# A change to a kernel

A Trainium2 kernel in Tile for eight cores. Each change is traced through the code before it is run; then its result is given, and at the end why.

## The inputs

From the reference program:

~~~python
kernel_name = 'mk_macaron_d2_jaxref_r8_a8c8f8'
~~~

The reference program's inputs, by name, type and shape, before any split over the cores:

~~~text
L0_attn_x: bfloat16 [1, 2048, 128]
L0_attn_Wq: bfloat16 [128, 128]
L0_attn_Wk: bfloat16 [128, 128]
L0_attn_Wv: bfloat16 [128, 128]
L0_attn_Wo: bfloat16 [128, 128]
L0_ffn_Wr: bfloat16 [8, 128]
L0_ffn_We: bfloat16 [8, 128, 128]
L1_attn_Wq: bfloat16 [128, 128]
L1_attn_bq: bfloat16 [128]
L1_attn_Wk: bfloat16 [128, 128]
L1_attn_bk: bfloat16 [128]
L1_attn_Wv: bfloat16 [128, 128]
L1_attn_bv: bfloat16 [128]
L1_attn_Wo: bfloat16 [128, 128]
L1_attn_bo: bfloat16 [128]
L1_ffn_Wr: bfloat16 [128, 8]
L1_ffn_br: bfloat16 [8]
L1_ffn_W1: bfloat16 [8, 128, 512]
L1_ffn_b1: bfloat16 [8, 512]
L1_ffn_W2: bfloat16 [8, 512, 128]
L1_ffn_b2: bfloat16 [8, 128]
~~~

## The kernel

This version passes the check below.

~~~python
import concourse.bass as bass
from concourse import mybir
F32 = mybir.dt.float32
BF = mybir.dt.bfloat16
U32 = mybir.dt.uint32
ALU = mybir.AluOpType
AF = mybir.ActivationFunctionType
AX = mybir.AxisListType
GROUPS = [list(range(8))]
E_PE, E_ACT, E_DVE = mybir.EngineType.PE, mybir.EngineType.Activation, mybir.EngineType.DVE
SHARD = ("core_a", "core_b", "hbm")
def input_shard_spec():
    return {"L0_attn_x": (None, SHARD, None)}
def kernel(tc, ins, outs):
    nc = tc.nc
    PE, DVE, ACT, POOL, SP = nc.tensor, nc.vector, nc.scalar, nc.gpsimd, nc.sync
    out = outs[0]
    SYNC = mybir.DependencyInfo(mybir.DependencyClass.Sync, mybir.DependencyReason.DATA)
    ACT.preload_act_table_set("natural_log_exp_and_others")
    pid_pe = PE.partition_id()
    with tc.sbuf_pool(name="sb", bufs=1) as sb, tc.psum_pool(name="ps", bufs=1) as pp:
        BANK = 2048
        uid = [0]
        def T(shape, dt=F32, name=None):
            uid[0] += 1
            n = f"{name or 't'}_{uid[0]}"
            return sb.tile(shape, dt, name=n, tag=n)
        def P(shape, bank, dt=F32, name=None):
            uid[0] += 1
            n = f"{name or 'p'}_{uid[0]}"
            return pp.tile(shape, dt, name=n, tag=n, offset=bank * BANK)
        def table(name, after, before=()):
            i = ACT.preload_act_table_set(name)
            tc.add_manual_dep(i.ins, after.ins.name, SYNC, reason="table order")
            return i
        def load(shape, src, name, eng=SP, dt=BF):
            t = T(shape, dt, name)
            i = eng.dma_start(out=t[:], in_=src)
            return t, i
        xin, _ = load([128, 2, 128], ins["L0_attn_x"].rearrange("o (p c) d -> p (o c) d", c=2), "xin")
        wr0, _ = load([8, 128], ins["L0_ffn_Wr"][:, :], "wr0")
        we, _ = load([128, 8, 128], ins["L0_ffn_We"].rearrange("e d f -> d e f"), "we")
        sq = {}
        for n in ["L0_attn_Wk", "L0_attn_Wv", "L0_attn_Wq", "L0_attn_Wo"]:
            sq[n], _ = load([128, 128], ins[n][:, :], n)
        late = []
        def load_late(shape, src, name):
            t, i = load(shape, src, name)
            late.append(i)
            return t
        for n in ["L1_attn_Wk", "L1_attn_Wv", "L1_attn_Wq", "L1_attn_Wo"]:
            sq[n] = load_late([128, 128], ins[n][:, :], n)
        wr1 = load_late([128, 8], ins["L1_ffn_Wr"][:, :], "wr1")
        w1 = load_late([128, 8, 512], ins["L1_ffn_W1"].rearrange("e d h -> d e h"), "w1")
        cols = T([128, 3], BF, "cols")
        for j, n in enumerate(["L1_attn_bq", "L1_attn_bk", "L1_attn_bv"]):
            late.append(SP.dma_start(out=cols[:, j : j + 1], in_=ins[n].rearrange("(p o) -> p o", o=1)))
        bo_row = load_late([1, 128], ins["L1_attn_bo"].rearrange("(o d) -> o d", o=1), "bo_row")
        br_row = load_late([1, 8], ins["L1_ffn_br"].rearrange("(o d) -> o d", o=1), "br_row")
        b1 = load_late([8, 512], ins["L1_ffn_b1"][:, :], "b1")
        b2 = load_late([8, 128], ins["L1_ffn_b2"][:, :], "b2")
        w2 = T([128, 8, 4, 128], BF, "w2")
        w2_dma = SP.dma_start(out=w2[:], in_=ins["L1_ffn_W2"].rearrange("e (p k) f -> p e k f", k=4))
        dz = T([128, 512], BF, "dz")
        DVE.memset(dz[:], 0.0)
        ident = T([128, 128], BF, "ident")
        DVE.memset(ident[:], 0.0)
        POOL.affine_select(out=ident[:], in_=ident[:], pattern=[[-1, 128]], compare_op=ALU.not_equal, fill=1.0, base=0, channel_multiplier=1)
        iota8 = T([128, 8], F32, "iota8")
        POOL.iota(iota8[:], pattern=[[1, 8]], base=0, channel_multiplier=0, allow_small_or_imprecise_dtypes=True)
        J = T([128, 8, 128], BF, "J")
        DVE.memset(J[:], -1.0)
        for ee in range(8):
            POOL.affine_select(out=J[:, ee], in_=J[:, ee], pattern=[[-1, 128]], compare_op=ALU.not_equal, fill=float(ee), base=0, channel_multiplier=1)
        ones = T([128, 128], BF, "ones")
        DVE.memset(ones[:], 1.0)
        upper = T([128, 128], BF, "upper")
        POOL.memset(upper[:], 0.0)
        POOL.affine_select(out=upper[:], in_=upper[:], pattern=[[-1, 128]], compare_op=ALU.is_ge, fill=1.0, base=0, channel_multiplier=1)
        before = T([8, 8, 128], BF, "before")
        POOL.memset(before[:], 0.0)
        POOL.affine_select(out=before[:], in_=before[:], pattern=[[-1, 8], [0, 128]], compare_op=ALU.is_ge, fill=1.0, base=0, channel_multiplier=1)
        eps5 = T([128, 1], F32, "eps5")
        POOL.memset(eps5[:], 1e-5)
        mhalf = T([128, 2], F32, "mhalf")
        POOL.memset(mhalf[:], -0.5)
        eps6 = T([128, 1], F32, "eps6")
        POOL.memset(eps6[:], 1e-6)
        hm = T([128, 16], F32, "hm")
        POOL.memset(hm[:], 1.0)
        POOL.affine_select(out=hm[:], in_=hm[:], pattern=[[-8, 16]], compare_op=ALU.is_ge, fill=0.0, base=0, channel_multiplier=1)
        POOL.affine_select(out=hm[:], in_=hm[:], pattern=[[8, 16]], compare_op=ALU.is_ge, fill=0.0, base=7, channel_multiplier=-1)
        v9 = T([128, 2, 16, 9], BF, "v9")
        hmb = T([128, 16], BF, "hmb")
        hm4 = T([128, 4], F32, "hm4")
        hv = hm[:].rearrange("p (g j) -> p g j", j=4)
        hs = T([128, 2, 4], F32, "hs")
        v9all = T([128, 8, 2, 16, 9], BF, "v9all")
        def more_constants(after):
            ops = [POOL.memset(v9[:], 1.0), POOL.tensor_copy(hmb[:], hm[:])]
            ops.append(POOL.tensor_tensor(out=hs[:], in0=hv[:, 0:2], in1=hv[:, 2:4], op=ALU.add))
            ops.append(POOL.tensor_tensor(out=hm4[:], in0=hs[:, 0], in1=hs[:, 1], op=ALU.add))
            for i in range(8):
                ops.append(POOL.memset(v9all[:, i], 1.0))
            for i in ops:
                tc.add_manual_dep(i.ins, after.ins.name, SYNC, reason="after the first exchange")
        x = T([128, 2, 128], F32, "x")
        pw = P([128, 8], 7, BF, "pw")
        PE.transpose(pw[:], wr0[:], ident[0:8, 0:8])
        wr0T = T([128, 8], BF, "wr0T")
        ACT.copy(wr0T[:], pw[:])
        def transposed(names, bank, after=None):
            pw = P([128, 4, 128], bank, BF, "pw")
            for j, n in enumerate(names):
                i = PE.transpose(pw[:, j, :], sq[n][:], ident[:])
                if after is not None:
                    tc.add_manual_dep(i.ins, after.ins.name, SYNC, reason="off the critical path")
            t = T([128, 4, 128], BF, "wT")
            ACT.copy(t[:], pw[:])
            return t
        def b3(ap, n):
            return ap.unsqueeze(2).to_broadcast([ap.shape[0], ap.shape[1], n])
        io28 = iota8[:].unsqueeze(1).to_broadcast([128, 2, 8])
        def warm(k, lhsT, bank):
            t = P([128, 512], bank, F32, "warm")
            for _ in range(k):
                PE.matmul(t[:], lhsT, dz[:], start=True, stop=True)
        class Norm:
            def __init__(self, xt, cs=(0, 1), bank=6):
                self.xt, self.cs, self.bank = xt, cs, bank
                self.a, self.b = cs[0], cs[-1] + 1
                st = T([128, 2, 6], F32, "st")
                self.mv = T([128, 2, 2], F32, "mv")
                for c in cs:
                    DVE.bn_stats(st[:, c, :], xt[:, c, :])
                for c in cs:
                    DVE.bn_aggr(self.mv[:, c, :], st[:, c, :])
            def centred(self):
                self.xc = T([128, 2, 128], BF, "xc")
                self.xcT = T([128, 2, 128], BF, "xcT")
                pt = P([128, 2, 128], self.bank, BF, "pt")
                for c in self.cs:
                    DVE.tensor_scalar(self.xc[:, c, :], self.xt[:, c, :], self.mv[:, c, 0:1], None, ALU.subtract)
                    PE.transpose(pt[:, c, :], self.xc[:, c, :], ident[:])
                DVE.tensor_copy(self.xcT[:, self.a : self.b], pt[:, self.a : self.b])
                return self
            def rstd(self):
                ln = T([128, 2], F32, "ln")
                self.rs = T([128, 2], F32, "rs")
                s = slice(self.a, self.b)
                ACT.activation(ln[:, s], self.mv[:, s, 1], AF.Ln, bias=eps5[:])
                self.rs_op = ACT.activation(self.rs[:, s], ln[:, s], AF.Exp, scale=-0.5)
                return self
            def rstd_pool(self):
                ve = T([128, 2], F32, "ve")
                self.rs = T([128, 2], F32, "rs")
                s = slice(self.a, self.b)
                DVE.tensor_single_scalar(ve[:, s], self.mv[:, s, 1], 1e-5, ALU.add)
                POOL.tensor_tensor(out=self.rs[:, s], in0=ve[:, s], in1=mhalf[:, s], op=ALU.pow)
                return self
            def scaled(self):
                self.xn = T([128, 2, 128], BF, "xn")
                for c in self.cs:
                    DVE.tensor_scalar(self.xn[:, c, :], self.xt[:, c, :], self.mv[:, c, 0:1], self.rs[:, c : c + 1], ALU.subtract, ALU.mult)
                return self
            def transposes(self, bank):
                self.pt2 = P([128, 2, 128], bank, BF, "pt")
                for c in self.cs:
                    PE.transpose(self.pt2[:, c, :], self.xn[:, c, :], ident[:])
                return self
            def scaledT(self, bank):
                self.transposes(bank)
                self.xnT = T([128, 2, 128], BF, "xnT")
                DVE.tensor_copy(self.xnT[:, self.a : self.b], self.pt2[:, self.a : self.b])
                return self
        def moe0(xt, w0, extra):
            n = Norm(xt)
            warm(w0, dz[:, 0:128], 5)
            n.rstd()
            n.centred()
            warm(1, n.xc[:, 0, :], 5)
            lg = P([128, 2, 8], 7, F32, "lg")
            for c in range(2):
                PE.matmul(lg[:, c, :], n.xcT[:, c, :], wr0T[:], start=True, stop=True)
            ys = T([128, 2, 8, 128], BF, "ys")
            def experts(c, hf):
                y = P([128, 4, 128], 2 * c + hf, F32, "y")
                PE.matmul(y[:], n.xcT[:, c, :], we[:, 4 * hf : 4 * hf + 4, :], start=True, stop=True)
                ACT.copy(ys[:, c, 4 * hf : 4 * hf + 4, :], y[:])
            experts(0, 0)
            experts(0, 1)
            m8 = T([128, 2, 8], F32, "m8")
            ix = T([128, 2, 8], U32, "ix")
            for c in range(2):
                DVE.max(m8[:, c, :], lg[:, c, :])
            for c in range(2):
                DVE.max_index(ix[:, c, :], m8[:, c, :], lg[:, c, :])
            eq = T([128, 2, 2, 8], BF, "eq")
            for k in range(2):
                DVE.tensor_tensor(out=eq[:, :, k, :], in0=io28, in1=b3(ix[:, :, k], 8), op=ALU.is_equal)
            pc = P([1, 8], 7, F32, "pc")
            for j in range(4):
                PE.matmul(pc[:], ones[:, 0:1], eq[:, j % 2, j // 2, :], start=j == 0, stop=j == 3)
            experts(1, 0)
            ixf = T([128, 2, 2], F32, "ixf")
            d = T([128, 2], F32, "d")
            DVE.tensor_tensor(out=d[:], in0=m8[:, :, 1], in1=m8[:, :, 0], op=ALU.subtract)
            DVE.tensor_copy(ixf[:], ix[:, :, 0:2])
            DVE.tensor_tensor(out=d[:], in0=d[:], in1=n.rs[:], op=ALU.mult)
            e = T([128, 2], F32, "e")
            ACT.activation(e[:], d[:], AF.Exp)
            D = T([128, 2, 2, 8, 128], BF, "D")
            DVE.tensor_scalar(D[:, 0, 0], J[:], ixf[:, 0, 0:1], None, ALU.is_equal)
            cnt = T([1, 8], BF, "cnt")
            DVE.tensor_copy(cnt[:], pc[:])
            allc = T([8, 8], BF, "allc")
            with tc.collective(replica_groups=GROUPS, shared_outs=[allc[:]], sems=1) as cc:
                inc = cc.remote_dma_broadcast_einops(allc[:], cnt[:], remote_sem=cc.sems[0], repeat="R p e -> S (R p) e")
                cc.wait_inc(cc.sems[0], inc, acquire=[allc[:]])
            s = T([128, 2], F32, "s")
            ga = T([128, 2, 2], F32, "ga")
            g = T([128, 4, 8], F32, "g")
            DVE.tensor_scalar(s[:], e[:], 2.0, 2.0, ALU.mult, ALU.add)
            DVE.tensor_scalar(D[:, 0, 1], J[:], ixf[:, 0, 1:2], None, ALU.is_equal)
            DVE.reciprocal(s[:], s[:])
            DVE.tensor_scalar(D[:, 1, 0], J[:], ixf[:, 1, 0:1], None, ALU.is_equal)
            DVE.tensor_tensor(out=ga[:, :, 0], in0=s[:], in1=n.rs[:], op=ALU.mult)
            DVE.tensor_scalar(D[:, 1, 1], J[:], ixf[:, 1, 1:2], None, ALU.is_equal)
            DVE.tensor_tensor(out=ga[:, :, 1], in0=ga[:, :, 0], in1=e[:], op=ALU.mult)
            DVE.tensor_tensor(out=g[:], in0=eq[:].rearrange("p c k e -> p (c k) e"), in1=b3(ga[:].rearrange("p c k -> p (c k)"), 8), op=ALU.mult)
            experts(1, 1)
            pos = P([128, 2, 8], 4, F32, "pos")
            for c in range(2):
                for j in range(4):
                    PE.matmul(pos[:, c, :], upper[:], eq[:, j // 2, j % 2, :], start=c + j == 0, stop=False, skip_group_check=True)
                if c == 1:
                    for k in range(2):
                        PE.matmul(pos[:, 1, :], ident[:], eq[:, 0, k, :], start=False, stop=False, skip_group_check=True)
            sel = [P([128, 2, 128], 6 + c, F32, "sel") for c in range(2)]
            def choose(c, k):
                for ee in range(8):
                    PE.matmul(sel[c][:, k, :], D[:, c, k, ee, :], ys[:, c, ee, :], start=ee + k == 0, stop=ee == 7, skip_group_check=True)
            choose(0, 0)
            choose(0, 1)
            choose(1, 0)
            for c in range(2):
                PE.matmul(pos[:, c, :], before[:, bass.ds(pid_pe, 1), :], allc[:], start=False, stop=True, skip_group_check=True)
            choose(1, 1)
            extra(n)
            gk = T([128, 2, 2, 8], F32, "gk")
            gv = g[:].rearrange("p (c k) e -> p c k e", k=2)
            for k in range(2):
                fin = DVE.scalar_tensor_tensor(out=gk[:, :, k], in0=pos[:], scalar=769.0, in1=gv[:, :, k], op0=ALU.is_lt, op1=ALU.mult)
            gs = T([128, 2, 2], F32, "gs")
            DVE.tensor_reduce(gs[:], gk[:], axis=AX.X, op=ALU.add)
            for k in range(2):
                for c in range(2):
                    DVE.scalar_tensor_tensor(out=x[:, c, :], in0=sel[c][:, k, :], scalar=gs[:, c, k : k + 1], in1=(xt if k == 0 else x)[:, c, :], op0=ALU.mult, op1=ALU.add)
            return fin
        def linattn(xt, w):
            n = Norm(xt)
            warm(3, dz[:, 0:128], 0)
            n.rstd().centred()
            warm(1, n.xc[:, 0, :], 0)
            pka = P([128, 2, 128], 5, F32, "pka")
            pkb = P([128, 2, 128], 4, F32, "pkb")
            pv = P([128, 2, 128], 3, F32, "pv")
            for c in range(2):
                PE.matmul(pka[:, c, :], n.xcT[:, c, :], w[:, 0, :], start=True, stop=True)
            for c in range(2):
                PE.matmul(pkb[:, c, :], n.xcT[:, c, :], w[:, 0, :], start=True, stop=True)
            for c in range(2):
                PE.matmul(pv[:, c, :], n.xcT[:, c, :], w[:, 1, :], start=True, stop=True)
            n.scaled().transposes(6)
            warm(3, n.xc[:, 0, :], 0)
            ek = T([128, 2, 128], F32, "ek")
            rk = T([128, 2, 128], F32, "rk")
            kf = T([128, 2, 128], BF, "kf")
            for c in range(2):
                ACT.activation(ek[:, c], pka[:, c], AF.Exp, scale=n.rs[:, c : c + 1])
                DVE.tensor_scalar(rk[:, c], pkb[:, c], n.rs[:, c : c + 1], 0.0, ALU.mult, ALU.max)
            for c in range(2):
                ACT.mul(v9[:, c, :, 0:8], pv[:, c].rearrange("p (h m) -> p h m", m=8), n.rs[:, c : c + 1])
            DVE.scalar_tensor_tensor(out=kf[:], in0=rk[:], scalar=1.0, in1=ek[:], op0=ALU.add, op1=ALU.min)
            pkk = P([128, 16, 9], 7, F32, "pkk")
            for c in range(2):
                PE.matmul(pkk[:], kf[:, c, :], v9[:, c, :, :], start=c == 0, stop=c == 1)
            n.xnT = T([128, 2, 128], BF, "xnT")
            DVE.tensor_copy(n.xnT[:], n.pt2[:])
            pqa = P([128, 256], 2, F32, "pqa")
            pqb = P([128, 256], 1, F32, "pqb")
            PE.matmul(pqa[:], w[:, 2, :], n.xnT[:], start=True, stop=True)
            PE.matmul(pqb[:], w[:, 2, :], n.xnT[:], start=True, stop=True)
            warm(4, n.xc[:, 0, :], 0)
            tm = T([128, 16, 9], F32, "tm")
            DVE.tensor_tensor(out=tm[:], in0=pkk[:], in1=b3(hm[:], 9), op=ALU.mult)
            kvc = T([128, 9], F32, "kvc")
            DVE.tensor_reduce(kvc[:], tm[:].rearrange("p h m -> p m h"), axis=AX.X, op=ALU.add)
            allk = T([128, 8, 9], F32, "allk")
            with tc.collective(replica_groups=GROUPS, shared_outs=[allk[:]], sems=1) as cc:
                inc = cc.remote_dma_broadcast_einops(allk[:], kvc[:], remote_sem=cc.sems[0], repeat="R p e -> S p R e")
                cc.wait_inc(cc.sems[0], inc, acquire=[allk[:]])
            eq = T([128, 256], F32, "eq")
            rq = T([128, 256], F32, "rq")
            qf = T([128, 256], BF, "qf")
            ACT.activation(eq[:], pqa[:], AF.Exp)
            DVE.tensor_single_scalar(rq[:], pqb[:], 0.0, ALU.max)
            DVE.scalar_tensor_tensor(out=qf[:], in0=rq[:], scalar=1.0, in1=eq[:], op0=ALU.add, op1=ALU.min)
            kvs = T([128, 9], F32, "kvs")
            got = DVE.tensor_reduce(kvs[:], allk[:].rearrange("p r m -> p m r"), axis=AX.X, op=ALU.add)
            ksb = T([128, 16, 8], BF, "ksb")
            DVE.tensor_scalar(ksb[:], b3(hm[:], 8), kvs[:, 8:9], None, ALU.mult)
            kvb = T([128, 16, 8], BF, "kvb")
            DVE.tensor_tensor(out=kvb[:], in0=b3(hm[:], 8), in1=kvs[:, 0:8].unsqueeze(1).to_broadcast([128, 16, 8]), op=ALU.mult)
            pd = P([128, 256], 5, F32, "pd")
            PE.matmul(pd[:], ksb[:], qf[:], start=True, stop=True)
            pn = P([128, 256], 4, F32, "pn")
            PE.matmul(pn[:], kvb[:], qf[:], start=True, stop=True)
            warm(3, ksb[:].rearrange("p h m -> p (h m)"), 0)
            den = T([128, 256], F32, "den")
            ACT.activation(den[:], pd[:], AF.Ln, bias=eps6[:])
            rden = T([128, 256], F32, "rden")
            at = T([128, 2, 128], BF, "at")
            po = [P([128, 128], 2 + c, F32, "po") for c in range(2)]
            for c in range(2):
                cs = slice(128 * c, 128 * c + 128)
                ACT.activation(rden[:, cs], den[:, cs], AF.Exp, scale=-1.0)
                DVE.tensor_tensor(out=at[:, c, :], in0=pn[:, cs], in1=rden[:, cs], op=ALU.mult)
                PE.matmul(po[c][:], at[:, c, :], w[:, 3, :], start=True, stop=True)
            for c in range(2):
                DVE.tensor_tensor(out=xt[:, c, :], in0=po[c][:], in1=xt[:, c, :], op=ALU.add)
            return got
        w1v = w1[:].rearrange("d e (p k) -> d e k p", k=4)
        b1v = b1[:].rearrange("e (p k) -> e k p", k=4)
        class Moe1:
            def __init__(self, xt, c):
                self.xt, self.c = xt, c
                self.D = T([128, 8, 128], BF, "D1")
                self.xm = T([128, 8, 128], BF, "xm")
                self.ys = T([128, 8, 128], BF, "ys1")
            def copy(self, eng, o, i):
                if eng == "A":
                    ACT.copy(o, i)
                else:
                    DVE.tensor_copy(o, i)
            def logits(self, n, bank):
                c = self.c
                self.n = n
                self.pl = P([128, 8], bank, F32, "pl")
                PE.matmul(self.pl[:], n.xcT[:, c, :], wr1[:], start=True, stop=True)
                self.lg = T([128, 8], F32, "lg1")
                DVE.scalar_tensor_tensor(out=self.lg[:], in0=self.pl[:], scalar=n.rs[:, c : c + 1], in1=brb[:], op0=ALU.mult, op1=ALU.add)
            def top1(self):
                self.m8 = T([128, 8], F32, "m8")
                DVE.max(self.m8[:], self.lg[:])
            def top1_index(self):
                self.ix = T([128, 8], U32, "ix")
                DVE.max_index(self.ix[:], self.m8[:], self.lg[:])
            def top1_float(self):
                self.ixf = T([128, 1], F32, "ixf")
                DVE.tensor_copy(self.ixf[:], self.ix[:, 0:1])
            def select(self, j):
                DVE.tensor_scalar(self.D[:, 4 * j : 4 * j + 4], J[:, 4 * j : 4 * j + 4], self.ixf[:], None, ALU.is_equal)
            def onehot(self):
                self.Mb = T([128, 8], BF, "Mb")
                DVE.tensor_scalar(self.Mb[:], iota8[:], self.ixf[:], None, ALU.is_equal)
            def onehotT(self, bank, eng):
                pmt = P([8, 128], bank, F32, "pmt")
                PE.matmul(pmt[:], self.Mb[:], ident[:], start=True, stop=True)
                self.MT = T([8, 128], BF, "MT")
                self.copy(eng, self.MT[:], pmt[:])
            def mask(self, j, bank, eng):
                pm = P([128, 4, 128], bank, F32, "pm")
                PE.matmul(pm[:], self.n.xn[:, self.c, :], self.D[:, 4 * j : 4 * j + 4, :], start=True, stop=True)
                self.copy(eng, self.xm[:, 4 * j : 4 * j + 4, :], pm[:])
            def up(self, bank, experts):
                if experts[0] == 0:
                    self.ph = P([128, 4, 128], bank, F32, "ph")
                for ee in experts:
                    for k in range(4):
                        PE.matmul(self.ph[:, k], w1v[:, ee, k, :], self.xm[:, ee], start=ee + k == 0, stop=False, skip_group_check=True)
            def up_bias(self):
                for k in range(4):
                    PE.matmul(self.ph[:, k], b1v[:, k, :], self.MT[:], start=False, stop=True, skip_group_check=True)
            def act(self):
                self.h = T([128, 4, 128], BF, "h")
                return ACT.activation(self.h[:], self.ph[:], AF.Gelu)
            def down(self, lo, hi, bank, eng):
                y = P([128, hi - lo, 128], bank, F32, "y1")
                for k in range(4):
                    PE.matmul(y[:], self.h[:, k, :], w2[:, lo:hi, k, :], start=k == 0, stop=k == 3)
                return lambda: self.copy(eng, self.ys[:, lo:hi, :], y[:])
            def combine(self, bank, o):
                pc = P([128, 128], bank, F32, "pcomb")
                PE.matmul(pc[:], self.MT[:], b2[:], start=True, stop=False)
                for ee in range(8):
                    PE.matmul(pc[:], self.D[:, ee, :], self.ys[:, ee, :], start=False, stop=ee == 7)
                DVE.scalar_tensor_tensor(out=o, in0=pc[:], scalar=0.5, in1=self.xt[:, self.c, :], op0=ALU.mult, op1=ALU.add)
        kT = None
        cst = {}
        def transposed(names, bank):
            pw = P([128, 4, 128], bank, BF, "pw")
            for j, n in enumerate(names):
                PE.transpose(pw[:, j, :], sq[n][:], ident[:])
            t = T([128, 4, 128], BF, "wT")
            ACT.copy(t[:], pw[:])
            return t
        def extra_a(n):
            cst["wA"] = transposed(["L0_attn_Wk", "L0_attn_Wv", "L0_attn_Wq", "L0_attn_Wo"], 5)
        def extra_b(n):
            cst["wB"] = transposed(["L1_attn_Wk", "L1_attn_Wv", "L1_attn_Wq", "L1_attn_Wo"], 5)
        with tc.manual_schedule(engines={E_PE, E_ACT, E_DVE}):
            fin = moe0(xin, 6, extra_a)
            more_constants(fin)
            for i in late:
                tc.add_manual_dep(i.ins, fin.ins.name, SYNC, reason="after the first exchange")
            got = linattn(x, cst["wA"])
            tc.add_manual_dep(w2_dma.ins, got.ins.name, SYNC, reason="after the second exchange")
            moe0(x, 3, extra_b)
        wB = cst["wB"]
        pb = P([128, 2, 128], 5, F32, "pb")
        PE.matmul(pb[0:1, 0, :], cols[:, 2:3], wB[:, 3, :], start=True, stop=True)
        PE.matmul(pb[:, 1, 0:8], ones[0:1, :], br_row[:], start=True, stop=True)
        brow = T([1, 128], BF, "brow")
        bvo = T([1, 128], F32, "bvo")
        colf = T([128, 2], F32, "colf")
        brb = T([128, 8], F32, "brb")
        bqm = T([128, 4], F32, "bqm")
        def small_constants():
            DVE.tensor_tensor(out=brow[:], in0=bvo[:], in1=bo_row[:], op=ALU.add)
            DVE.tensor_copy(colf[:], cols[:, 0:2])
            DVE.tensor_scalar(bqm[:], hm4[:], colf[:, 0:1], None, ALU.mult)
        kT = T([128, 8, 2, 128], BF, "kT")
        qb = T([128, 2, 128], BF, "qb")
        qm = T([128, 2, 4, 128], BF, "qm")
        xall = [None, None]
        an = [T([128, 16, 8], BF, "an") for _ in range(2)]
        kmx = T([16, 2, 4], F32, "kmx")
        qmx = T([16, 2], F32, "qmx")
        xo = T([128, 2, 128], BF, "xo")
        def keys(c, slots, src):
            pk = P([128, 2, 2, 128], 7, F32, "pk")
            m = len(slots)
            for j, i in enumerate(slots):
                PE.matmul(pk[:, 0, j, :], wB[:, 0, :], src(i), start=True, stop=True)
            for j, i in enumerate(slots):
                PE.matmul(pk[:, 1, j, :], src(i), wB[:, 1, :], start=True, stop=True)
            i = slots[0]
            DVE.tensor_scalar(kT[:, i : i + m, c, :], pk[:, 0, 0:m], colf[:, 1:2], None, ALU.add)
            return lambda: DVE.tensor_copy(v9all[:, i : i + m, c, :, 0:8], pk[:, 1, 0:m].rearrange("p i (h m) -> p i h m", m=8))
        def more_keys(c, slots):
            keys(c, slots, lambda i: xall[c][:, bass.ds((pid_pe + i) % 8, 1), :])()
        def send(n, c):
            xa = T([128, 8, 128], BF, "xall")
            with tc.collective(replica_groups=GROUPS, shared_outs=[xa[:]], sems=1) as cc:
                inc = cc.remote_dma_broadcast_einops(xa[:], n.xnT[:, c, :], remote_sem=cc.sems[0], repeat="R p e -> S p R e")
                cc.wait_inc(cc.sems[0], inc, acquire=[xa[:]])
            xall[c] = xa
        def queries(n, c, bank, bank2):
            pq = P([128, 128], bank, F32, "pq1")
            PE.matmul(pq[:], wB[:, 2, :], n.xnT[:, c, :], start=True, stop=True)
            if bank2 is not None:
                pa = P([128, 128], bank2, F32, "pq2")
                PE.matmul(pa[:], wB[:, 2, :], n.xnT[:, c, :], start=True, stop=True)
                for j in (2, 3):
                    ACT.activation(qm[:, c, j, :], pa[:], AF.Identity, bias=bqm[:, j : j + 1], scale=hm4[:, j : j + 1])
            DVE.tensor_scalar(qb[:, c], pq[:], colf[:, 0:1], None, ALU.add)
            for j in range(2 if bank2 is not None else 4):
                DVE.tensor_scalar(qm[:, c, j, :], qb[:, c], hm4[:, j : j + 1], None, ALU.mult)
        entries = [(hf, c, i, hq) for hf in range(2) for c in range(2) for i in range(8) for hq in range(4)]
        units = [(entries[0:3], 0), (entries[3:4], 3)]
        nbank = 0
        for lo, hi in ((4, 64), (64, 128)):
            for j in range(lo, hi, 3):
                units.append((entries[j : min(j + 3, hi)], nbank))
                nbank = 3 - nbank
        lastA = [u for u, (es_, _) in enumerate(units) if es_[0][0] == 0][-1]
        po = [P([128, 16, 9], 6, F32, "po"), None]
        ess = {}
        started = [False, False]
        def scores(u):
            ent, b0 = units[u]
            m = len(ent)
            pS = P([128, m, 4, 128], b0, F32, "pS")
            for j, (hf, c, i, hq) in enumerate(ent):
                r = slice(32 * hq, 32 * hq + 32)
                PE.matmul(pS[:, j], kT[r, i, c, :], qm[r, hf, :, :], start=True, stop=True)
            es = sb.tile([128, 3, 4, 128], BF, name=f"es_{u}", tag="es", bufs=4)
            ess[u] = es
            return ACT.activation(es[:, 0:m], pS[:], AF.Exp, scale=8.0 ** -0.5)
        def av(u):
            es = ess.pop(u)
            for j, (hf, c, i, hq) in enumerate(units[u][0]):
                for h4 in range(4):
                    hh = 4 * hq + h4
                    PE.matmul(po[hf][:, hh, :], es[:, j, h4, :], v9all[:, i, c, hh, :],
                              start=not started[hf], stop=(i == 7 and c == 1), skip_group_check=True)
                    started[hf] = True
        def squares(src, n):
            t = T([128, n], BF, "sq")
            DVE.tensor_tensor(out=t[:], in0=src, in1=src, op=ALU.mult)
            return t
        def sums(t, n, dst):
            ps = P([16, n], 7, F32, "psq")
            PE.matmul(ps[:], hmb[:], t[:], start=True, stop=True)
            DVE.tensor_reduce(dst, ps[:], axis=AX.X, op=ALU.max)
        def divide(hf, p):
            rd = T([128, 16], F32, "rd")
            DVE.reciprocal(rd[:], p[:, :, 8])
            DVE.tensor_tensor(out=an[hf][:], in0=p[:, :, 0:8], in1=b3(rd[:], 8), op=ALU.mult)
        ef = T([128, 16, 128], BF, "ef")
        eT = T([128, 16, 128], BF, "eT")
        mx = T([128, 1], F32, "mx")
        mx4 = T([128, 4], F32, "mx4")
        qh = T([128, 128], BF, "qh")
        acc = T([128, 16, 9], F32, "acc")
        def true_max(hf):
            ks = kT[:].rearrange("p i c t -> p (i c t)")
            with tc.For_i(0, 16) as j:
                hh = bass.ds(j, 1)
                DVE.tensor_scalar(qh[:], qb[:, hf], hm[:, hh], None, ALU.mult)
                for b in range(4):
                    pS = P([128, 512], 6, F32, "pF")
                    PE.matmul(pS[:], qh[:], ks[:, 512 * b : 512 * b + 512], start=True, stop=True)
                    DVE.tensor_reduce(mx4[:, b : b + 1], pS[:], axis=AX.X, op=ALU.max)
                DVE.tensor_reduce(mx[:], mx4[:], axis=AX.X, op=ALU.max)
                DVE.tensor_single_scalar(mx[:], mx[:], -(8.0 ** -0.5), ALU.mult)
                for b in range(4):
                    pS = P([128, 512], 6, F32, "pF")
                    PE.matmul(pS[:], qh[:], ks[:, 512 * b : 512 * b + 512], start=True, stop=True)
                    ACT.activation(ef[:, 4 * b : 4 * b + 4].rearrange("p c k -> p (c k)"), pS[:], AF.Exp, bias=mx[:], scale=8.0 ** -0.5)
                    pT = P([128, 4, 128], 7, BF, "pT")
                    for ch in range(4):
                        PE.transpose(pT[:, ch, :], ef[:, 4 * b + ch, :], ident[:])
                    DVE.tensor_copy(eT[:, 4 * b : 4 * b + 4], pT[:])
                pf = P([128, 9], 6, F32, "pf")
                for ch in range(16):
                    PE.matmul(pf[:], eT[:, ch, :], v9all[:, ch // 2, ch % 2, hh, :], start=ch == 0, stop=ch == 15)
                DVE.tensor_copy(acc[:, hh, :], pf[:])
            divide(hf, acc)
        flag = []
        def check():
            pr = T([16, 3], F32, "pr")
            DVE.tensor_reduce(pr[:, 0:1], kmx[:].rearrange("p c j -> p (c j)"), axis=AX.X, op=ALU.max)
            DVE.tensor_reduce(pr[:, 1:2], qmx[:], axis=AX.X, op=ALU.max)
            DVE.tensor_tensor(out=pr[:, 2:3], in0=pr[:, 0:1], in1=pr[:, 1:2], op=ALU.mult)
            ok = T([16, 1], BF, "ok")
            DVE.tensor_single_scalar(ok[:], pr[:, 2:3], 8.0 * 75.0 * 75.0, ALU.is_le)
            return ok
        def check2(ok):
            pf = P([1, 1], 7, F32, "pflag")
            PE.matmul(pf[:], ok[:], ones[0:16, 0:1], start=True, stop=True)
            fl = T([1, 1], mybir.dt.int32, "fl")
            DVE.tensor_copy(fl[:], pf[:])
            return fl
        def guard(hf):
            with tc.If(flag[0] < 16):
                true_max(hf)
        def project_out(hf, banks):
            pt = P([128, 128], banks[0], BF, "pt")
            PE.transpose(pt[:], an[hf][:].rearrange("p h m -> p (h m)"), ident[:])
            aT = T([128, 128], BF, "aT")
            DVE.tensor_copy(aT[:], pt[:])
            return aT
        def project_out2(hf, banks, aT):
            px = P([128, 128], banks[1], F32, "px")
            PE.matmul(px[:], ones[0:1, 0:128], brow[:], start=True, stop=False)
            PE.matmul(px[:], aT[:], wB[:, 3, :], start=False, stop=True)
            DVE.tensor_tensor(out=x[:, hf, :], in0=px[:], in1=x[:, hf, :], op=ALU.add)
        with tc.manual_schedule(engines={E_PE, E_ACT, E_DVE}):
            A, B = Moe1(x, 0), Moe1(x, 1)
            ACT.copy(brb[:], pb[:, 1, 0:8])
            ACT.copy(bvo[:], pb[0:1, 0, :])
            n = Norm(x)
            warm(5, dz[:, 0:128], 4)
            n.rstd().centred()
            n.xn = T([128, 2, 128], BF, "xn")
            def xn(c):
                DVE.tensor_scalar(n.xn[:, c, :], x[:, c, :], n.mv[:, c, 0:1], n.rs[:, c : c + 1], ALU.subtract, ALU.mult)
            warm(1, n.xc[:, 0, :], 4)
            xn(0)
            A.logits(n, 6)
            B.logits(n, 7)
            warm(6, n.xc[:, 0, :], 4)
            A.top1()
            B.top1()
            A.top1_index()
            B.top1_index()
            A.top1_float()
            B.top1_float()
            A.select(0)
            A.mask(0, 0, "A")
            A.select(1)
            A.mask(1, 1, "A")
            A.onehot()
            xn(1)
            B.select(0)
            B.select(1)
            B.onehot()
            warm(2, n.xc[:, 0, :], 4)
            A.up(5, (0, 1, 2, 3))
            A.onehotT(6, "A")
            B.mask(0, 2, "D")
            B.mask(1, 3, "A")
            B.onehotT(7, "D")
            A.up(5, (4, 5, 6, 7))
            A.up_bias()
            A.act()
            B.up(4, (0, 1, 2, 3))
            small_constants()
            A.down(0, 4, 0, "D")()
            A.down(4, 8, 1, "A")()
            B.up(4, (4, 5, 6, 7))
            B.up_bias()
            A.combine(6, x[:, 0, :])
            g = B.act()
            table("natural_log_exp_and_others", g)
            B.down(0, 4, 2, "A")()
            nA = Norm(x, (0,)).rstd_pool()
            B.down(4, 8, 3, "A")()
            nA.scaled().scaledT(6)
            send(nA, 0)
            vA = keys(0, [0], lambda i: nA.xnT[:, 0, :])
            queries(nA, 0, 6, 1)
            B.combine(5, x[:, 1, :])
            vA()
            steps = {}
            def at_step(u, f):
                steps.setdefault(u, []).append(f)
            st = {}
            def b_norm():
                st["n"] = Norm(x, (1,)).rstd_pool()
            def b_send():
                st["n"].scaled().scaledT(7)
                send(st["n"], 1)
            def b_own():
                queries(st["n"], 1, 7, None)
                keys(1, [0], lambda i: st["n"].xnT[:, 1, :])()
            at_step(0, b_norm)
            at_step(1, lambda: more_keys(0, [1, 2]))
            at_step(2, b_send)
            at_step(3, lambda: more_keys(0, [3, 4]))
            at_step(4, lambda: more_keys(0, [5, 6]))
            at_step(6, b_own)
            at_step(8, lambda: more_keys(0, [7]))
            at_step(9, lambda: more_keys(1, [1, 2]))
            at_step(11, lambda: more_keys(1, [3, 4]))
            at_step(13, lambda: more_keys(1, [5, 6]))
            at_step(14, lambda: more_keys(1, [7]))
            jobs = [(kT[:, 2 * j : 2 * j + 2, c, :], 256, kmx[:, c, j : j + 1]) for c in range(2) for j in range(4)]
            jobs += [(qb[:, c], 128, qmx[:, c : c + 1]) for c in range(2)]
            sq_t = {}
            for m, (src, w, dst) in enumerate(jobs):
                lo = 9 + m if m < 4 else 12 + m // 2
                at_step(lo, lambda m=m, src=src, w=w: sq_t.__setitem__(m, squares(src, w)))
                at_step(lo + 1 if m < 4 else 11 + m, lambda m=m, w=w, dst=dst: sums(sq_t[m], w, dst))
            at_step(21, lambda: st.__setitem__("ok", check()))
            at_step(22, lambda: st.__setitem__("fl", check2(st["ok"])))
            A2, B2 = Moe1(x, 0), Moe1(x, 1)
            LAG = 2
            def fin_A():
                divide(0, po[0])
                guard(0)
            u0 = lastA + LAG
            at_step(u0 - 1, lambda: flag.append(nc.values_load(st["fl"][:], min_val=0, max_val=16)))
            at_step(u0, fin_A)
            at_step(u0 + 1, lambda: st.__setitem__("aT", project_out(0, (6, 6))))
            at_step(u0 + 2, lambda: project_out2(0, (6, 6), st["aT"]))
            def a_norm():
                st["a"] = Norm(x, (0,), 6)
                st["a"].rstd()
                st["a"].centred().scaled()
            at_step(u0 + 3, a_norm)
            at_step(u0 + 4, lambda: A2.logits(st["a"], 6))
            def a_route():
                A2.top1()
                A2.top1_index()
                A2.top1_float()
                A2.select(0)
                A2.select(1)
                A2.onehot()
            at_step(u0 + 5, a_route)
            at_step(u0 + 6, lambda: A2.onehotT(6, "D"))
            at_step(u0 + 7, lambda: A2.mask(0, 6, "D"))
            at_step(u0 + 8, lambda: A2.mask(1, 6, "D"))
            for ee in range(8):
                at_step(u0 + 10 + ee, lambda ee=ee: A2.up(6, (ee,)))
            at_step(u0 + 18, lambda: A2.up_bias())
            for u in range(len(units)):
                last_exp = scores(u)
                if u >= LAG:
                    av(u - LAG)
                for f in steps.pop(u, []):
                    f()
                if u == lastA + LAG - 1:
                    po[1] = P([128, 16, 9], 7, F32, "po")
            for f in [f for u in sorted(steps) for f in steps[u]]:
                f()
            b0 = units[-1][1]
            wb = b0 + 1
            fb = [b for b in range(6) if b not in (b0, wb)]
            av(len(units) - 2)
            warm(3, ident[:], wb)
            av(len(units) - 1)
            table("gelu_and_others", last_exp)
            g = A2.act()
            divide(1, po[1])
            warm(1, ident[:], wb)
            guard(1)
            aT = project_out(1, (fb[0], fb[1]))
            A2.down(0, 4, fb[2], "A")()
            project_out2(1, (fb[0], fb[1]), aT)
            A2.down(4, 8, fb[3], "A")()
            n = Norm(x, (1,), fb[0]).rstd_pool()
            n.centred()
            B2.logits(n, fb[1])
            n.scaled()
            warm(2, n.xc[:, 1, :], wb)
            B2.top1()
            A2.combine(6, xo[:, 0, :])
            B2.top1_index()
            B2.top1_float()
            B2.select(0)
            B2.select(1)
            B2.onehot()
            B2.mask(0, fb[2], "A")
            B2.mask(1, fb[3], "D")
            B2.onehotT(fb[1], "A")
            B2.up(b0, range(8))
            B2.up_bias()
            B2.act()
            warm(2, n.xc[:, 1, :], wb)
            for j, (bank, eng) in enumerate(zip((fb[0], fb[1], fb[2], fb[3]), "ADAD")):
                B2.down(2 * j, 2 * j + 2, bank, eng)()
            B2.combine(6, xo[:, 1, :])
        xg = T([128, 8, 2, 128], BF, "xg")
        outv = out.rearrange("o (r p c) d -> p (o r) c d", r=8, c=2)
        with tc.collective(replica_groups=GROUPS, shared_outs=[xg[:]], sems=2) as cc:
            for c in range(2):
                inc = cc.remote_dma_broadcast_einops(xg[:, :, c, :], xo[:, c, :], remote_sem=cc.sems[c], repeat="R p d -> S p R d")
                cc.wait_inc(cc.sems[c], inc, acquire=[xg[:, :, c, :]])
        SP.dma_start(out=outv, in_=xg[:])
~~~

## The check

Each version is built for the chip and then run in the instruction-level simulator with its race detector on. The run must end, and the outputs must be finite and agree with the reference within bounds. A version can fail by a data race, a semaphore race, a deadlock, NaN or inf, wrong values, a read of memory that it has not written, or a refusal by the build. The simulator fills memory that was never written with NaN and refuses most reads of bytes that still belong to an earlier tile. Tile gives a tile its slot at its first write; tiles of one tag take their slots in the order in which the code first writes them, while other ready work may be reordered; a deadlock over slots is found when the kernel is built. The race detector takes semaphore waits and drains, with what follows from them, as order. Queue order serves between TensorE's matmuls and transposes, except in the row-tile case below; on another engine it does not order a compute instruction's write after an earlier compute instruction's read, whatever the distance. It also counts as data races, when nothing orders them, two engines on one PSUM bank and 32-partition quadrant, reads included; two matmuls from different row tiles of one tiling mode into one bank and quadrant; and two Pool instructions in which different Q7 cores both read or both write the same 16 partitions, the cores being counted from each operand's start partition. A wait on an engine's compute instruction covers its earlier compute instructions. Most reads of SBUF or PSUM bytes last written under another tensor's name are refused, padding included.

## Change 1, to the kernel above

~~~diff
--- before.py
+++ after.py
@@ -391,10 +391,19 @@
                     PE.matmul(y[:], self.h[:, k, :], w2[:, lo:hi, k, :], start=k == 0, stop=k == 3)
                 return lambda: self.copy(eng, self.ys[:, lo:hi, :], y[:])
             def combine(self, bank, o):
-                pc = P([128, 128], bank, F32, "pcomb")
-                PE.matmul(pc[:], self.MT[:], b2[:], start=True, stop=False)
-                for ee in range(8):
-                    PE.matmul(pc[:], self.D[:, ee, :], self.ys[:, ee, :], start=False, stop=ee == 7)
+                self.combine1(bank)
+                self.combine2()
+                self.residual(o)
+            def combine1(self, bank):
+                self.pc = P([128, 128], bank, F32, "pcomb")
+                PE.matmul(self.pc[:], self.MT[:], b2[:], start=True, stop=False)
+                for ee in range(4):
+                    PE.matmul(self.pc[:], self.D[:, ee, :], self.ys[:, ee, :], start=False, stop=False)
+            def combine2(self):
+                for ee in range(4, 8):
+                    PE.matmul(self.pc[:], self.D[:, ee, :], self.ys[:, ee, :], start=False, stop=ee == 7)
+            def residual(self, o):
+                pc = self.pc
                 DVE.scalar_tensor_tensor(out=o, in0=pc[:], scalar=0.5, in1=self.xt[:, self.c, :], op0=ALU.mult, op1=ALU.add)
         kT = None
         cst = {}
@@ -610,9 +619,12 @@
             small_constants()
             A.down(0, 4, 0, "D")()
             A.down(4, 8, 1, "A")()
-            B.up(4, (4, 5, 6, 7))
+            A.combine1(6)
+            B.up(4, (4,))
+            A.combine2()
+            A.residual(x[:, 0, :])
+            B.up(4, (5, 6, 7))
             B.up_bias()
-            A.combine(6, x[:, 0, :])
             g = B.act()
             table("natural_log_exp_and_others", g)
             B.down(0, 4, 2, "A")()
@@ -644,25 +656,24 @@
             at_step(6, b_own)
             at_step(8, lambda: more_keys(0, [7]))
             at_step(9, lambda: more_keys(1, [1, 2]))
-            at_step(11, lambda: more_keys(1, [3, 4]))
-            at_step(13, lambda: more_keys(1, [5, 6]))
+            at_step(10, lambda: more_keys(1, [3, 4]))
+            at_step(12, lambda: more_keys(1, [5, 6]))
             at_step(14, lambda: more_keys(1, [7]))
             jobs = [(kT[:, 2 * j : 2 * j + 2, c, :], 256, kmx[:, c, j : j + 1]) for c in range(2) for j in range(4)]
             jobs += [(qb[:, c], 128, qmx[:, c : c + 1]) for c in range(2)]
             sq_t = {}
             for m, (src, w, dst) in enumerate(jobs):
-                lo = 9 + m if m < 4 else 12 + m // 2
-                at_step(lo, lambda m=m, src=src, w=w: sq_t.__setitem__(m, squares(src, w)))
-                at_step(lo + 1 if m < 4 else 11 + m, lambda m=m, w=w, dst=dst: sums(sq_t[m], w, dst))
-            at_step(21, lambda: st.__setitem__("ok", check()))
-            at_step(22, lambda: st.__setitem__("fl", check2(st["ok"])))
+                at_step(11 + m, lambda m=m, src=src, w=w: sq_t.__setitem__(m, squares(src, w)))
+                at_step(12 + m, lambda m=m, w=w, dst=dst: sums(sq_t[m], w, dst))
+            at_step(22, lambda: st.__setitem__("ok", check()))
+            at_step(23, lambda: st.__setitem__("fl", check2(st["ok"])))
             A2, B2 = Moe1(x, 0), Moe1(x, 1)
             LAG = 2
             def fin_A():
                 divide(0, po[0])
                 guard(0)
-            u0 = lastA + LAG
-            at_step(u0 - 1, lambda: flag.append(nc.values_load(st["fl"][:], min_val=0, max_val=16)))
+            u0 = lastA + LAG + 1
+            at_step(u0, lambda: flag.append(nc.values_load(st["fl"][:], min_val=0, max_val=16)))
             at_step(u0, fin_A)
             at_step(u0 + 1, lambda: st.__setitem__("aT", project_out(0, (6, 6))))
             at_step(u0 + 2, lambda: project_out2(0, (6, 6), st["aT"]))
@@ -692,7 +703,7 @@
                     av(u - LAG)
                 for f in steps.pop(u, []):
                     f()
-                if u == lastA + LAG - 1:
+                if u == lastA + LAG:
                     po[1] = P([128, 16, 9], 7, F32, "po")
             for f in [f for u in sorted(steps) for f in steps[u]]:
                 f()
@@ -700,24 +711,24 @@
             wb = b0 + 1
             fb = [b for b in range(6) if b not in (b0, wb)]
             av(len(units) - 2)
-            warm(3, ident[:], wb)
             av(len(units) - 1)
             table("gelu_and_others", last_exp)
-            g = A2.act()
             divide(1, po[1])
-            warm(1, ident[:], wb)
+            warm(2, ident[:], wb)
             guard(1)
+            ACT.preload_act_table_set("gelu_and_others")
             aT = project_out(1, (fb[0], fb[1]))
-            A2.down(0, 4, fb[2], "A")()
+            A2.act()
             project_out2(1, (fb[0], fb[1]), aT)
-            A2.down(4, 8, fb[3], "A")()
             n = Norm(x, (1,), fb[0]).rstd_pool()
+            yA = A2.down(0, 4, fb[2], "A")
             n.centred()
+            yA()
             B2.logits(n, fb[1])
+            yA = A2.down(4, 8, fb[3], "A")
             n.scaled()
-            warm(2, n.xc[:, 1, :], wb)
+            yA()
             B2.top1()
-            A2.combine(6, xo[:, 0, :])
             B2.top1_index()
             B2.top1_float()
             B2.select(0)
@@ -725,6 +736,7 @@
             B2.onehot()
             B2.mask(0, fb[2], "A")
             B2.mask(1, fb[3], "D")
+            A2.combine(6, xo[:, 0, :])
             B2.onehotT(fb[1], "A")
             B2.up(b0, range(8))
             B2.up_bias()
~~~

### Trace

1. The hunks in order.
- Hunk 1: `combine` becomes `combine1` (experts 0–3, with the `self.pc` PSUM tile), `combine2` (experts 4–7) and `residual` (DVE into `o`).
- Hunk 2: `A.combine1(6)`, `A.combine2()` and `A.residual` move between `B.up(4, (4,))` and `B.up(4, (5, 6, 7))`; banks 6 and 4.
- Hunk 3: `more_keys(1, ...)` moves to steps 10 and 12; squares and sums go to 11+m and 12+m; the checks go to 22 and 23; `u0 = lastA + LAG + 1`; the flag load is at `u0`. Bank 7 (`pk`, `psq`, `pflag`).
- Hunk 4: `po[1]` on bank 7 is declared at `u == lastA + LAG`.
- Hunk 5: tail. Warms are dropped, `A2.act()` moves behind `guard(1)`, a table preload is added, and the copies of `A2.down` are deferred.
- Hunk 6: `A2.combine(6, ...)` comes after `B2.mask`.

2. Hunk 1. Is the accumulation group still whole? `combine1` has `start=True` on the `b2` product, then experts 0..3 with both flags false; `combine2` runs 4..7 with `stop=ee == 7`. That is nine matmuls into one [128,128] F32 tile of 512 bytes per partition, within one bank. `residual` reads the same tile. The arithmetic is unchanged.

3. Hunk 2. Can the interleaved `B.up` clear A's partial sum? `B.up(4, ...)` writes `ph` on bank 4, `pc` is on bank 6. The Trainium skill's PSUM page says that a first matmul clears bits in its own 2 KiB bank only. `B.up(4, (4,))` has `experts[0] == 4`, so `self.ph` is kept and `start=ee + k == 0` is false. Bank 6 was last held by `pmt` of `A.onehotT(6, "A")`, copied out earlier in program order. `ys[0:4]` is copied by DVE and `ys[4:8]` by ACT, both issued before; Tile follows those reads. Closed.

4. Units. There are 2*2*8*4 = 128 entries. Unit 0 is entries 0–2, unit 1 is entry 3, units 2..21 cover 4..63 (20 units), units 22..43 cover 64..127 (22 units). Unit 21 is `entries[61:64]`, hf 0, so `lastA` = 21. Unit 22 is `entries[64:67]`, hf 1. `LAG` = 2, so `u0` was 23 and is now 24.

5. Steps of hunk 3. Is any key needed before it exists? `xall[1]` is set at step 2. Keys c=1, slots 3 and 4, come at step 10; their first entry is 32+12 = 44, in unit 2+13 = 15. Slots 5 and 6 come at step 12, first entry 52, unit 18. Slot 7 comes at step 14, entry 60, unit 20. Squares m=0 at 11 read slots 0 and 1 of c=0; m=4 at 15 reads c=1; m=7 at 18 reads slots 6 and 7, written at 12 and 14; m=9 at 20, its sums at 21. `check` at 22 has all of `kmx` and `qmx`. `pflag` at 23 is on bank 7 and is copied by DVE in the same step. Each bank 7 tile is read out before the next one is first written. Closed.

6. Hunk 4. Is `po[1]` present when `av` needs it? At u=23 `av(21)` is hf 0 only; after the steps of 23 the line `po[1] = P([128, 16, 9], 7, F32, "po")` runs; at u=24 `av(22)` writes it. So it is declared in time, and bank 7 has no later `pflag`.

7. What else uses bank 7 while `po[1]` is live? The loop body is `last_exp = scores(u)`, then `av(u - LAG)`, then `steps.pop(u, [])`. At u=24: scores(24); `av(22)`, which writes `po[1][:, hh, :]` and so takes bank 7; then the flag load and `fin_A`. `fin_A` runs `divide(0, po[0])` and `guard(0)`. `guard(0)` traces `true_max(0)` inside `tc.If`, and its body holds `pT = P([128, 4, 128], 7, BF, "pT")` with PE transposes into it. So `pT` asks for bank 7 after `po[1]` has been first written.

8. When does `po[1]` let bank 7 go? `av(23)`..`av(43)` still write it and `divide(1, po[1])` in the tail is its last reader. All are behind `guard(0)` in program order, and the section is `tc.manual_schedule(engines={E_PE, E_ACT, E_DVE})`, which fixes that order on PE and DVE. `pT` waits for `divide(1, po[1])`, which waits behind `guard(0)`. This is a cycle.

9. Does the branch not being taken save it? The body is traced and given slots whatever the flag; a deadlock over slots is found when the kernel is built. Before the change, `fin_A` ran at u=23, behind `av(21)`, and the first write of `po[1]` came at u=24, so `pT` had already gone. That explains why the earlier timing closed.

10. Hunk 5. `guard(1)` traces `true_max(1)`, with `pF` and `pf` on bank 6. Who holds bank 6 there? `A2.up(6, (ee,))` at u0+10..u0+17 = 34..41 and `up_bias` at 42 fill `A2.ph` on bank 6. Its only reader is `A2.act()`, formerly in front of `guard(1)` and now behind `project_out`, after the guard. `pF` waits for the release of `ph`, which needs `A2.act()`, behind the guard on ACT. A second cycle of the same kind.

11. Rest of the tail. The last unit is entry 127 with bank 3 (42 units alternating from 0, the last at 3), so `b0` = 3, `wb` = 4, `fb` = [0, 1, 2, 5]. `A2.down` uses banks 2 and 5, and each deferred copy is called before `B2.mask` reuses them. `pt` of the norm on bank 0 follows `project_out`'s copy; `B2.logits` on bank 1 follows `project_out2`'s reader. `A2.combine(6)` follows `A2.act()`. The new preload has no tile. No further fault.

12. Weighing. The split of `combine` and the new steps close. The two guards each ask for a bank whose holder is read only later in a fixed order: bank 7 by `pT` in `guard(0)` and bank 6 by `pF` in `guard(1)`. Both are independent of data and schedule, and the first is met while slots are assigned, before anything runs. The forecast is a deadlock found at the build.

Verdict before the run: it deadlocks (chance of passing: 4 in 100).

### Result

The version deadlocked.

~~~text
concourse.bass_interp.DeadlockException: Deadlock detected!
Tile pT_309_1520 (needed by I-1489, BassTileConditionalBlock from kernel.py::566) is waiting for a slot of tag 'pT_309' (without tag= or offset=, a tile's tag is its name) of pool 'ps' (bufs=1); live tiles on the bytes of that tag's free slots: po_301_1453.
If tiles on the same bytes must be live at the same time, give one of them other bytes, for example with offset= or a larger ring window.
Core 0, ins I-1575, InstMatmult from kernel.py::496 deadlocked waiting for instruction I-1489, BassTileConditionalBlock from kernel.py::566 to start in instruction I-1575
Core 0, ins I-1576, InstMatmult from kernel.py::496 deadlocked waiting for instruction I-1575, InstMatmult from kernel.py::496 to start in instruction I-1576
Core 0, ins I-1577, InstMatmult from kernel.py::496 deadlocked waiting for instruction I-1576, InstMatmult from kernel.py::496 to start in instruction I-1577
Core 0, ins I-1579, InstActivation from kernel.py::499 deadlocked waiting for instruction I-1575, InstMatmult from kernel.py::496 to complete in instruction I-1579
Core 0, ins I-1579, InstActivation from kernel.py::499 deadlocked waiting for instruction I-1577, InstMatmult from kernel.py::496 to complete in instruction I-1579
Core 0, ins I-1579, InstActivation from kernel.py::499 deadlocked waiting for instruction I-1489, BassTileConditionalBlock from kernel.py::566 to start in instruction I-1579
Core 0, ins I-1580, InstMatmult from kernel.py::505 deadlocked waiting for instruction I-1577, InstMatmult from kernel.py::496 to start in instruction I-1580
Core 0, ins I-1581, InstMatmult from kernel.py::505 deadlocked waiting for instru
~~~

## Trying a fix

Steps 7 and 8 found it: pT_309_1520, needed by conditional block I-1489, wants bank 7, where po_301_1453 is live. Step 10 found the same slip on bank 6. A repair must keep each guard on the bank that its own divide(hf, po[hf]) frees: 6 + hf.

~~~diff
--- before.py
+++ after.py
@@ -530,5 +530,5 @@
                 DVE.tensor_scalar(qh[:], qb[:, hf], hm[:, hh], None, ALU.mult)
                 for b in range(4):
-                    pS = P([128, 512], 6, F32, "pF")
+                    pS = P([128, 512], 6 + hf, F32, "pF")
                     PE.matmul(pS[:], qh[:], ks[:, 512 * b : 512 * b + 512], start=True, stop=True)
                     DVE.tensor_reduce(mx4[:, b : b + 1], pS[:], axis=AX.X, op=ALU.max)
@@ -536,12 +536,12 @@
                 DVE.tensor_single_scalar(mx[:], mx[:], -(8.0 ** -0.5), ALU.mult)
                 for b in range(4):
-                    pS = P([128, 512], 6, F32, "pF")
+                    pS = P([128, 512], 6 + hf, F32, "pF")
                     PE.matmul(pS[:], qh[:], ks[:, 512 * b : 512 * b + 512], start=True, stop=True)
                     ACT.activation(ef[:, 4 * b : 4 * b + 4].rearrange("p c k -> p (c k)"), pS[:], AF.Exp, bias=mx[:], scale=8.0 ** -0.5)
-                    pT = P([128, 4, 128], 7, BF, "pT")
+                    pT = P([128, 4, 128], 6 + hf, BF, "pT")
                     for ch in range(4):
                         PE.transpose(pT[:, ch, :], ef[:, 4 * b + ch, :], ident[:])
                     DVE.tensor_copy(eT[:, 4 * b : 4 * b + 4], pT[:])
-                pf = P([128, 9], 6, F32, "pf")
+                pf = P([128, 9], 6 + hf, F32, "pf")
                 for ch in range(16):
                     PE.matmul(pf[:], eT[:, ch, :], v9all[:, ch // 2, ch % 2, hh, :], start=ch == 0, stop=ch == 15)
~~~

In guard(0) every fallback tile takes bank 6, freed by divide(0, po[0]); in guard(1) every one takes bank 7, freed by divide(1, po[1]), so A2.ph may stay on bank 6. The new risk is pF and pT alternating on one bank: exp reads pF before the transposes, and tensor_copy reads pT before the next pF. pF and pf already share a bank so. Each tile fits 2 KiB. A hidden fault in the moved tail remains possible, but a pass is likely. Chance of passing: 85 in 100.

The patched version passed the check.

The run confirms that the change builds and passes with each guard's PSUM tiles on bank `6 + hf`; the patched version was not run on a chip. The patch cures the fault and keeps the change's order. It gives up overlap between `pF` and `pT` in the fallback. "A repair must keep each guard on the bank" is too strong: with the old banks, `guard(0)` in front of `av(22)` and `A2.act()` in front of `guard(1)` would break the two cycles too.

## Why change 1 failed

The rule is stated by the check: a deadlock over slots is found when the kernel is built, and a tile takes its slot at its first write. In a manually ordered section, a tile asked for inside a conditional block therefore needs the last reader of an earlier holder of its bytes from outside the block in front of that block, where that reader's engine is one whose order is fixed.

Before the change, `guard(0)` came at step 23 and `av(22)` first wrote `po[1]` at step 24, and `A2.act()` stood before `guard(1)`. The change moved `guard(0)` to step 24, behind `av(22)`, while the last reader `divide(1, po[1])` stayed behind the guard. The place where `po[1]` is bound moves no slot by itself.

On a chip. The build stops while the instructions are being ordered, so no program exists and nothing reaches a chip.

The trace in hindsight. The forecast was right. Steps 7 and 8 decided it, and step 9's question about an untaken branch is settled by the message. Step 1 is false in one detail: `A.combine1(6)` stands before `B.up(4, (4,))`, and only `A.combine2()` and `A.residual` stand between the two `B.up` calls; nothing in the forecast rests on it.

Step 10's second cycle was not run separately, since the build stopped at the first. From the code it holds. The patched version lacks it, because `guard(1)` takes its PSUM tiles on bank 7, which `divide(1, po[1])` has freed, and `ph` may keep bank 6 until `A2.act()`.

To carry over. When a change shifts a step, or moves a tile's last reader, across a conditional block in a manually ordered section, list every PSUM bank the block's body takes. For each bank, check that its earlier holder's last reader comes before the block.
